# Chunk-wise transposes of the first normalised rows, an earlier start for the score projection, and moving the x2 stores to the sync engine's pipelined program

A Trainium2 kernel in raw Bass, reviewed for correctness before it was run.

## The reference

~~~python
import numpy as np
import jax
import jax.numpy as jnp
def _softmax(x, axis=-1):
    return jax.nn.softmax(x, axis=axis)
def _gelu(x):
    return jax.nn.gelu(x, approximate=True)
def _silu(x):
    return jax.nn.silu(x)
def _sigmoid(x):
    return jax.nn.sigmoid(x)
def _layernorm(x, axis=-1, eps=1e-05):
    m = jnp.mean(x, axis=axis, keepdims=True)
    v = jnp.var(x, axis=axis, keepdims=True)
    return (x - m) / jnp.sqrt(v + eps)
def _scatter_add(tgt, idx, src, axis=0):
    return tgt.at[idx].add(src)
def _segment_sum(src, seg, n):
    return jax.ops.segment_sum(src, seg, n)
kernel_name = 'mk_decoder_preln_d1_seqx_r2_945b1c'
def setup_inputs(seed: int=0):
    np.random.seed(seed)
    _w = jnp.asarray
    def _rec_inputs():
        import jax
        import jax.numpy as jnp
        _rk = jax.random.key(seed)
        x = -0.0002928 + 1 * jax.random.normal(jax.random.fold_in(_rk, 1), (4, 1024, 512), jnp.float32)
        _lenS = 1024 - jax.random.randint(jax.random.fold_in(_rk, 7), (4,), 0, max(1, 1024 // 4) + 1, jnp.int32)
        _lenS2 = 64 - jax.random.randint(jax.random.fold_in(_rk, 8), (4,), 0, max(1, 64 // 4) + 1, jnp.int32)
        _ctx_1024P = jax.random.normal(jax.random.fold_in(_rk, 11), (4, 16, 512), jnp.float32)
        _ctx_1024c = jax.random.dirichlet(jax.random.fold_in(_rk, 511), 0.3 * jnp.ones((16,), jnp.float32), (4, 64))
        _ctx_1024t = jnp.einsum('bsk,bkd->bsd', _ctx_1024c, _ctx_1024P)
        _ctx_1024t = _ctx_1024t * jax.lax.rsqrt(jnp.mean(jnp.square(_ctx_1024t)) + 1e-12) * 0.953939
        ctx_1024 = -1.39393e-06 + 0.999914 * (_ctx_1024t + 0.3 * jax.random.normal(jax.random.fold_in(_rk, 611), (4, 64, 512), jnp.float32))
        _validS = jnp.arange(1024)[None, :] < _lenS[:, None]
        _validS2 = jnp.arange(64)[None, :] < _lenS2[:, None]
        _causal = jnp.tril(jnp.ones((1024, 1024), dtype=bool))
        mask_Bx1xSxS2_ik1 = jnp.where(jnp.broadcast_to(_validS2[:, None, None, :], (4, 1, 1024, 64)), 1, 0).astype(jnp.int32)
        return (x, ctx_1024, mask_Bx1xSxS2_ik1)
    x, ctx_1024, mask_Bx1xSxS2_ik1 = _rec_inputs()
    def _L0_attn_setup():
        import jax, jax.numpy as jnp
        import numpy as np
        B, S, E, H, BS = (4, 2048, 512, 512, 128)
        key = jax.random.key(seed)
        k1, k2, k3, k4 = jax.random.split(key, 4)
        x = jax.random.normal(k1, (B, S, E), dtype=jnp.float32)
        W_qkv = jax.random.normal(k2, (E, 3 * H), dtype=jnp.float32) * E ** (-0.5)
        W_out = jax.random.normal(k3, (H, H), dtype=jnp.float32) * H ** (-0.5)
        b_out = jax.random.normal(k4, (H,), dtype=jnp.float32) * 0.01
        return {'x': x, 'W_qkv': W_qkv, 'W_out': W_out, 'b_out': b_out}
    _L0_attn_all = _L0_attn_setup()
    _L0_attn_in = {k: v for k, v in _L0_attn_all.items() if k in ('W_qkv', 'W_out', 'b_out')}
    del _L0_attn_all
    def _L0_xattn_setup():
        import jax, jax.numpy as jnp
        import numpy as np
        HIDDEN = 512
        HEADS = 16
        HEAD_DIM = HIDDEN // HEADS
        SCALE = HEAD_DIM ** (-0.5)
        NEG_INF = -1000000000.0
        def _split_heads(x):
            B, S, _ = x.shape
            return x.reshape(B, S, HEADS, HEAD_DIM).transpose(0, 2, 1, 3)
        key = jax.random.key(seed)
        ks = jax.random.split(key, 12)
        B, Sq, Sk = (2, 1024, 1024)
        inp = {'query': jax.random.normal(ks[0], (B, Sq, HIDDEN), jnp.float32), 'key': jax.random.normal(ks[1], (B, Sk, HIDDEN), jnp.float32), 'value': jax.random.normal(ks[2], (B, Sk, HIDDEN), jnp.float32), 'mask': jax.random.randint(ks[3], (B, 1, Sq, Sk), 0, 2, jnp.int32), 'Wq': jax.random.normal(ks[4], (HIDDEN, HIDDEN), jnp.float32) * 0.02, 'bq': jax.random.normal(ks[5], (HIDDEN,), jnp.float32) * 0.02, 'Wk': jax.random.normal(ks[6], (HIDDEN, HIDDEN), jnp.float32) * 0.02, 'bk': jax.random.normal(ks[7], (HIDDEN,), jnp.float32) * 0.02, 'Wv': jax.random.normal(ks[8], (HIDDEN, HIDDEN), jnp.float32) * 0.02, 'bv': jax.random.normal(ks[9], (HIDDEN,), jnp.float32) * 0.02, 'Wo': jax.random.normal(ks[10], (HIDDEN, HIDDEN), jnp.float32) * 0.02}
        return inp
    _L0_xattn_all = _L0_xattn_setup()
    _L0_xattn_in = {k: v for k, v in _L0_xattn_all.items() if k in ('Wq', 'bq', 'Wk', 'bk', 'Wv', 'bv', 'Wo')}
    del _L0_xattn_all
    def _L0_ffn_setup():
        import jax, jax.numpy as jnp
        import numpy as np
        N_EMBD = 512
        N_STATE = 2048
        key = jax.random.key(seed)
        k_x, k_w1, k_b1, k_w2, k_b2 = jax.random.split(key, 5)
        x = jax.random.normal(k_x, (4, 1024, N_EMBD), dtype=jnp.float32)
        w1 = jax.random.normal(k_w1, (N_EMBD, N_STATE), dtype=jnp.float32) * (1.0 / np.sqrt(N_EMBD))
        b1 = jax.random.normal(k_b1, (N_STATE,), dtype=jnp.float32) * 0.02
        w2 = jax.random.normal(k_w2, (N_STATE, N_EMBD), dtype=jnp.float32) * (1.0 / np.sqrt(N_STATE))
        b2 = jax.random.normal(k_b2, (N_EMBD,), dtype=jnp.float32) * 0.02
        return {'x': x, 'w1': w1, 'b1': b1, 'w2': w2, 'b2': b2}
    _L0_ffn_all = _L0_ffn_setup()
    _L0_ffn_in = {k: v for k, v in _L0_ffn_all.items() if k in ('w1', 'b1', 'w2', 'b2')}
    del _L0_ffn_all
    return {'x': x, 'ctx_1024': ctx_1024, 'mask_Bx1xSxS2_ik1': mask_Bx1xSxS2_ik1, 'L0_attn_W_qkv': _L0_attn_in['W_qkv'], 'L0_attn_W_out': _L0_attn_in['W_out'], 'L0_attn_b_out': _L0_attn_in['b_out'], 'L0_xattn_Wq': _L0_xattn_in['Wq'], 'L0_xattn_bq': _L0_xattn_in['bq'], 'L0_xattn_Wk': _L0_xattn_in['Wk'], 'L0_xattn_bk': _L0_xattn_in['bk'], 'L0_xattn_Wv': _L0_xattn_in['Wv'], 'L0_xattn_bv': _L0_xattn_in['bv'], 'L0_xattn_Wo': _L0_xattn_in['Wo'], 'L0_ffn_w1': _L0_ffn_in['w1'], 'L0_ffn_b1': _L0_ffn_in['b1'], 'L0_ffn_w2': _L0_ffn_in['w2'], 'L0_ffn_b2': _L0_ffn_in['b2']}
def reference(x, ctx_1024, mask_Bx1xSxS2_ik1, L0_attn_W_qkv, L0_attn_W_out, L0_attn_b_out, L0_xattn_Wq, L0_xattn_bq, L0_xattn_Wk, L0_xattn_bk, L0_xattn_Wv, L0_xattn_bv, L0_xattn_Wo, L0_ffn_w1, L0_ffn_b1, L0_ffn_w2, L0_ffn_b2):
    import jax
    import jax.numpy as jnp
    def _L0_attn_ref(x, W_qkv, W_out, b_out):
        import jax, jax.numpy as jnp
        import numpy as np
        B, S, E, H, BS = (4, 2048, 512, 512, 128)
        b, s, e = x.shape
        h = W_out.shape[1]
        nb = s // BS
        qkv = x @ W_qkv
        q, k, v = jnp.split(qkv, 3, axis=-1)
        def blk(t):
            return t.reshape(b, nb, BS, h)
        scale = h ** (-0.5)
        scores = jnp.einsum('bnqd,bnkd->bnqk', blk(q), blk(k)) * scale
        causal = jnp.tril(jnp.ones((BS, BS), dtype=bool))
        scores = jnp.where(causal, scores, -jnp.inf)
        scores = scores - jnp.max(scores, axis=-1, keepdims=True)
        p = jnp.exp(scores)
        p = p / (jnp.sum(p, axis=-1, keepdims=True) + 1e-06)
        out = jnp.einsum('bnqk,bnkd->bnqd', p, blk(v)).reshape(b, s, h)
        return out @ W_out.T + b_out
    def _L0_xattn_ref(query, key, value, mask, Wq, bq, Wk, bk, Wv, bv, Wo):
        import jax, jax.numpy as jnp
        import numpy as np
        HIDDEN = 512
        HEADS = 16
        HEAD_DIM = HIDDEN // HEADS
        SCALE = HEAD_DIM ** (-0.5)
        NEG_INF = -1000000000.0
        def _split_heads(x):
            B, S, _ = x.shape
            return x.reshape(B, S, HEADS, HEAD_DIM).transpose(0, 2, 1, 3)
        B, Sq, _ = query.shape
        q = _split_heads(query @ Wq.T + bq)
        k = _split_heads(key @ Wk.T + bk)
        v = _split_heads(value @ Wv.T + bv)
        scores = jnp.einsum('bhqd,bhkd->bhqk', q, k) * SCALE
        scores = jnp.where(mask == 0, NEG_INF, scores)
        attn = jax.nn.silu(scores)
        out = jnp.einsum('bhqk,bhkd->bhqd', attn, v)
        out = out.transpose(0, 2, 1, 3).reshape(B, Sq, HIDDEN)
        return out @ Wo.T
    def _L0_ffn_ref(x, w1, b1, w2, b2):
        import jax, jax.numpy as jnp
        import numpy as np
        N_EMBD = 512
        N_STATE = 2048
        h = jax.nn.gelu(jnp.einsum('bse,eh->bsh', x, w1) + b1, approximate=False)
        return jnp.einsum('bsh,he->bse', h, w2) + b2
    x = x + _L0_attn_ref(_layernorm(x, axis=-1), L0_attn_W_qkv, L0_attn_W_out, L0_attn_b_out)
    x = x + _L0_xattn_ref(_layernorm(x, axis=-1), ctx_1024, ctx_1024, mask_Bx1xSxS2_ik1, L0_xattn_Wq, L0_xattn_bq, L0_xattn_Wk, L0_xattn_bk, L0_xattn_Wv, L0_xattn_bv, L0_xattn_Wo)
    x = x + _L0_ffn_ref(_layernorm(x, axis=-1), L0_ffn_w1, L0_ffn_b1, L0_ffn_w2, L0_ffn_b2)
    return x
_drawn_inputs = setup_inputs
def setup_inputs(seed=0):
    import zlib
    import numpy as np
    out = dict(_drawn_inputs(seed))
    spreads = {}
    factors = {'L0_attn_b_out': 6.182, 'L0_xattn_bq': 3.485, 'L0_ffn_b1': 5.32, 'L0_ffn_b2': 3.717}
    for name, (base, spread) in spreads.items():
        noise = np.random.default_rng([zlib.crc32(name.encode()), seed]).standard_normal(out[name].shape)
        drawn = base * np.exp(spread * noise) if base else spread * noise
        out[name] = jnp.asarray(drawn.astype(out[name].dtype))
    for name, factor in factors.items():
        out[name] = (out[name] * factor).astype(out[name].dtype)
    return out
~~~

## The kernel before

This version passed the check below.

Parts that the change does not touch are left out, as marked.

~~~python
import concourse.bass as bass
from concourse import mybir
from contextlib import ExitStack
P = 128
BATCH, SEQ, E = 4, 1024, 512
EC = E // P
TILE = 512
NB = TILE // P
TILES = BATCH * SEQ // TILE
TILES_PER_BATCH = SEQ // TILE
KEYS = 64
HEADS, HEAD_DIM = 16, 32
PAIRS = HEADS // 2
HEADS_PER_CHUNK = P // HEAD_DIM
FF = 2048
FC = FF // P
LN_EPS = 1e-5
DEN_EPS = 1e-6
SELF_SCALE = float(E) ** -0.5
CROSS_SCALE = float(HEAD_DIM) ** -0.5
MASKED = -3.0e38
STAGES = 3
VALUE_BANK = (1, 2, 3, 4)
SELF_BANK = (0, 7)
SCORE_BANK = (0, 1, 2, 3, 5, 6, 7, 0)
OUT_BANK = (3, 4, 5, 1)
BLOCK_BANK = (6, 7, 0, 2)
PROJ_BANK = (3, 4, 5, 1)
FIRST_BANK = (4, 5, 6, 7)
LN3_BANK = (7, 5, 6, 4)
def decoder_layer_program(nc, x, ctxT, mask, wqkvT, woutT, b_out, xwqT, bq, xwkT, bk, xwvT, bv, xwoT,
                          w1, b1, w2, b2, out):
    fp32, fp32r, i32 = mybir.dt.float32, mybir.dt.float32r, mybir.dt.int32
    ALU, ACT, AX = mybir.AluOpType, mybir.ActivationFunctionType, mybir.AxisListType
    def product(pe, out_ap, lhs, rhs, start, stop):
        pe.matmul(out_ap, lhs[1], rhs[0], start=start, stop=False)
        pe.matmul(out_ap, lhs[0], rhs[1], start=False, stop=False)
# ... lines 38 to 44 left out
    x2_dram = nc.dram_tensor("x2_dram", (TILES * NB, P, E), fp32).ap()
    keys_dram = nc.dram_tensor("keys_dram", (BATCH, P, EC * KEYS), fp32).ap()
    values_dram = nc.dram_tensor("values_dram", (BATCH, P, E), fp32).ap()
    whole = ExitStack()
    with whole:
        def names(stack):
            def sb(name, shape, dt=fp32):
                return stack.enter_context(nc.sbuf_tensor(name, shape, dt))
            def pair(name, shape):
                return sb(name + "_hi", shape, fp32r), sb(name + "_lo", shape, fp32r)
            def sem(name):
                return stack.enter_context(nc.semaphore(name))
            return sb, pair, sem
        def at(hl, *index):
            return tuple(part[(slice(None),) + index] for part in hl)
        sb, pair, sem = names(whole)
        bank = [whole.enter_context(nc.psum_tensor(f"bank{i}", [P, TILE], fp32)) for i in range(8)]
# ... lines 62 to 100 left out
        def norm_rows(dve, rows_of, mv, rstd, ln, t):
            dve.wait_ge(ln[3], t + 1)
            for i in range(NB):
                dve.tensor_scalar(zn[:, i, :], rows_of(i), mv[:, i, 0:1], rstd[:, i:i + 1],
                                  ALU.subtract, ALU.mult).then_inc(ln[4], 1)
        def transposed_rows(pe, ready, t, i, to_bank, done):
            pe.wait_ge(ready, NB * t + i + 1)
            for c in range(EC):
                last = pe.transpose(bank[to_bank][:, cols(c)], zn[:, i, cols(c)], ident[:, :])
            last.then_inc(done, 1)
        def transpose_high(act, i, from_bank, done, made, t):
            act.wait_ge(done, NB * t + i + 1)
            act.activation(zT[0][:, :, cols(i)], chunks(bank[from_bank][:, :]), ACT.Copy).then_inc(made, 1)
        def transpose_low(dve, i, from_bank, hi_made, made, t):
            dve.wait_ge(hi_made, NB * t + i + 1)
            dve.tensor_tensor(zT[1][:, :, cols(i)], chunks(bank[from_bank][:, :]), f(zT[0][:, :, cols(i)]),
                              ALU.subtract).then_inc(made, 1)
        def load_ff_weights(sp, c):
            s = c % STAGES
            sp.dma_start(w1_raw[:, s, :, :], w1[:, cols(c)].rearrange("(c p) n -> p c n", p=P)
                         ).then_inc(w1_loaded[s], 16)
            sp.dma_start(w2_raw[:, s, :], w2[cols(c), :]).then_inc(w2_loaded[s], 16)
        def load_x2(sp, t, slot, i):
            sp.dma_start(resid[:, slot, i, :], x2_dram[t * NB + i, :, :]).then_inc(x2_loaded[i], 16)
        layer = ExitStack()
        with layer:
            sb, pair, sem = names(layer)
# ... lines 128 to 137 left out
            kv_stored = sem("kv_stored")
            def load_x(sp, t, i):
                sp.dma_start(x_in[:, i, :], x_blocks[t * NB + i, :, :]).then_inc(x_loaded[i], 16)
            setup = ExitStack()
            with setup:
                sb, pair, sem = names(setup)
                RAWS, PARTS = 2 * NB, 8
# ... lines 145 to 162 left out
                CHUNKS = [wqkvT[h * E + c * P:h * E + (c + 1) * P, :] for c in range(EC) for h in (0, 1)]
# ... lines 164 to 166 left out
                FOLDED = 24
                TARGET = [at(part, n % PARTS) for n in range(FOLDED)]
                TARGET += [at(w, c) for w in (wq, wo) for c in range(EC)]
                with nc.Block() as block:
# ... lines 171 to 192 left out
                    def _(act):
                        def split_high(n):
                            act.wait_ge(raw_loaded[n % RAWS], 16 * (n // RAWS + 1))
                            if PARTS <= n < FOLDED:
                                act.wait_ge(part_used, (n - PARTS) // 2 + 1)
                            act.activation(TARGET[n][0], raw(n), ACT.Copy).then_inc(split_hi, 1)
                        def evacuate_high(hl, banks, done, made):
                            act.wait_ge(done, 1)
                            for m in range(EC):
                                act.activation(hl[0][:, m, :], bank[banks + m][:, :], ACT.Copy).then_inc(made, 1)
                        for n in range(8):
                            split_high(n)
# ... lines 205 to 213 left out
                        evacuate_high(wvo, 4, wvo_done, wvo_hi)
                        for n in range(24, 32):
                            split_high(n)
                        act.wait_ge(bias_loaded, 64)
                        act.wait_ge(keys_done, 1)
                        for m in range(EC):
                            act.activation(keysT[:, :, m, :], bank[m][:, 0:BATCH * KEYS].rearrange(
                                "p (b k) -> p b k", b=BATCH), ACT.Identity, bias=bk_col[:, m:m + 1]
                                ).then_inc(keys_out, 1)
                        for i in range(NB):
                            transpose_high(act, i, i, z1T_done, z1T_hi, 0)
                    @block.vector
                    def _(dve):
                        def split_low(n):
                            dve.wait_ge(split_hi, n + 1)
                            dve.tensor_tensor(TARGET[n][1], raw(n), f(TARGET[n][0]), ALU.subtract
                                              ).then_inc(split_lo, 1)
                        def evacuate_low(hl, banks, hi, made):
                            for m in range(EC):
                                dve.wait_ge(hi, m + 1)
                                dve.tensor_tensor(hl[1][:, m, :], bank[banks + m][:, :], f(hl[0][:, m, :]),
                                                  ALU.subtract).then_inc(made, 1)
                        for n in range(8):
                            split_low(n)
                        for d in range(2):
                            dve.wait_ge(ctx_hi, d + 1)
                            dve.tensor_tensor(ctx2[1][:, :, :, d, :], ctx_raw[:, :, :, :],
                                              f(ctx2[0][:, :, :, d, :]), ALU.subtract).then_inc(ctx_lo, 1)
                        for n in range(8, 16):
                            split_low(n)
# ... lines 244 to 247 left out
                        for i in range(NB):
                            dve.wait_ge(x_loaded[i], 16)
                        norm_stats(dve, lambda i: x_in[:, i, :], mv1, ln1, 0)
                        norm_rows(dve, lambda i: x_in[:, i, :], mv1, rstd1, ln1, 0)
                        dve.wait_ge(bias_loaded, 64)
                        dve.wait_ge(values_done, 1)
                        for b in range(BATCH):
                            dve.tensor_tensor(values[:, b, :], bank[4 + b][:, :], bv_row[:, :], ALU.add
                                              ).then_inc(values_out, 1)
                        for i in range(NB):
                            transpose_low(dve, i, i, z1T_hi, z1T_lo, 0)
                    @block.gpsimd
                    def _(pool):
                        pool.memset(ident[:, :], 0.0).then_inc(filled, 1)
                        pool.memset(causal[:, :], 0.0).then_inc(filled, 1)
                        pool.memset(minus_half[:, :], -0.5).then_inc(filled, 1)
                        for part_ in (kb_hi, kb_lo, *vb):
                            pool.memset(f(part_[:, :, :]), 0.0).then_inc(filled, 1)
                        pool.wait_ge(filled, 7)
                        pool.affine_select(out=ident[:, :], in_=ident[:, :], compare_op=ALU.not_equal, fill=1.0,
# ... lines 268 to 275 left out
                        pool.wait_ge(shaped, 2)
                        pool.wait_ge(split_lo_pool, len(CHUNKS) - FOLDED)
                    @block.tensor
                    def _(pe):
                        def fold(first_chunk, banks, done):
                            for c in range(EC):
                                n = first_chunk + 2 * c
                                pe.wait_ge(split_lo, n + 2)
                                for m in range(EC):
                                    last = product(pe, bank[banks + m][:, :], at(part, n % PARTS, cols(m)),
                                                   at(part, (n + 1) % PARTS), c == 0, c == EC - 1)
                                last.then_inc(part_used if c < EC - 1 else done, 1)
                                if c == EC - 1:
                                    pe.wait_ge(done, 1)
# ... lines 290 to 294 left out
                        for c in range(EC):
                            pe.wait_ge(split_lo, 16 + c + 1)
                            for m in range(EC):
                                last = product(pe, bank[m][:, 0:BATCH * KEYS], at(part, (16 + c) % PARTS, cols(m)),
                                               at(ctx2, c, slice(None), 0), c == 0, c == EC - 1)
                        last.then_inc(keys_done, 1)
                        pe.wait_ge(wvo_lo, EC)
                        for c in range(EC):
                            pe.wait_ge(split_lo, 20 + c + 1)
                            for b in range(BATCH):
                                last = product(pe, bank[4 + b][:, :], at(ctx2, c, b), at(part, (20 + c) % PARTS),
                                               c == 0, c == EC - 1)
                        last.then_inc(values_done, 1)
                        pe.wait_ge(shaped, 2)
                        pe.wait_ge(keys_out, EC)
                        for i in range(NB):
                            transposed_rows(pe, z1_ready, 0, i, i, z1T_done)
            both = ExitStack()
            with both:
                sb, pair, sem = names(both)
                yv = pair("yv", [P, EC, TILE])
                qo = pair("qo", [P, EC, TILE])
                HALVES = cols(0, P // 2), cols(1, P // 2)
                attn = pair("attn", [P, 4, TILE])
                act_in = sb("act_in", [P, 3, TILE])
                mask_i = sb("mask_i", [P, TILE], i32)
# ... lines 321 to 339 left out
                BLOCKS, SECOND = [], []
# ... lines 341 to 346 left out
                for h in range(HEADS_PER_CHUNK):
                    r = cols(h % 2, KEYS)
                    BLOCKS.append((
                        tuple(v[r, :, :].rearrange("p (m o) n -> p m o n", o=2)[:, :, h // 2, cols(h, HEAD_DIM)]
                              for v in vb),
                        values_now[r, :].rearrange("p (m h e) -> p m h e", m=EC, e=HEAD_DIM)[:, :, h, :]))
                def self_scores(i, part_):
                    return bank[SELF_BANK[i // 2]][:, :].rearrange(
                        "p (i s n) -> p i s n", i=2, s=2)[:, i % 2, part_, :]
                def pipeline(engine, step):
                    step(0, None, 0)
                    step(1, 0, 1)
                    with engine.Fori(0, (TILES - 2) // 2) as n:
                        for u in range(2):
                            step(2 * n + u + 2, 2 * n + u + 1, u)
                    step(None, TILES - 1, 0)
                def first(t):
                    return isinstance(t, int) and t == 0
                with nc.Block() as block:
                    @block.sync
                    def _(sp):
                        def load_mask(t):
                            for d in range(2):
                                sp.dma_start(mask_i[d * KEYS:(d + 1) * KEYS, :], mask[t, :, :]
                                             ).then_inc(mask_loaded, 16)
                        def load_kv(t):
                            batch = t // TILES_PER_BATCH
                            sp.dma_start(keys_now[:, :, :].rearrange("p c k -> p (c k)"), keys_dram[batch, :, :]
                                         ).then_inc(kv_loaded, 16)
                            sp.dma_start(values_now[:, :], values_dram[batch, :, :]).then_inc(kv_loaded, 16)
                        sp.wait_ge(kv_stored, 32)
                        load_kv(0)
                        load_mask(0)
                        with sp.Fori(0, TILES - 1) as t:
                            for i in range(NB):
                                sp.wait_ge(x1_ready, NB * t + i + 1)
                                load_x(sp, t + 1, i)
                            sp.wait_ge(kv_ready, len(BLOCKS) * (t + 1))
                            load_kv(t + 1)
                            sp.wait_ge(s2_masked, PAIRS * (t + 1))
                            load_mask(t + 1)
                        for i in range(NB):
                            sp.wait_ge(x1_ready, NB * (TILES - 1) + i + 1)
                            sp.dma_start(x_in[:, i, :], x2_dram[i, :, :]).then_inc(x_loaded[i], 16)
                        for c in range(STAGES):
                            load_ff_weights(sp, c)
                    @block.gpsimd
                    def _(pool):
                        def silu_low(b, j):
                            pool.wait_ge(attn_full, PAIRS * b + j + 1)
                            pool.tensor_tensor(attn[1][:, j % 4, :], act_in[:, j % 3, :], f(attn[0][:, j % 4, :]),
                                               ALU.subtract).then_inc(attn_lo, 1)
                        def step(a, b, par):
                            if a is not None and not first(a):
                                norm_rstd(pool, mv1, ve1, rstd1, ln1, a)
# ... lines 402 to 406 left out
                            if a is not None:
                                pool.wait_ge(z1_ready, NB * (a + 1))
                                for i in range(NB):
                                    pool.tensor_tensor(x_in[:, i, :], x_in[:, i, :], bout_row[:, :], ALU.add
# ... lines 411 to 418 left out
                    def _(act):
                        def y_high(a, m):
                            act.wait_ge(y_done, EC * a + m + 1)
                            act.activation(yv[0][:, m, :], bank[4 + m][:, :], ACT.Copy).then_inc(y_hi, 1)
                        def v_high(a, i):
                            act.wait_ge(v_done, NB * a + i + 1)
                            act.activation(yv[0][:, i, :], bank[VALUE_BANK[i]][:, :], ACT.Copy).then_inc(v_hi, 1)
                        def o_high(b, m):
                            act.wait_ge(o_done, EC * b + m + 1)
                            act.activation(qo[0][:, m, :], bank[OUT_BANK[m]][:, :], ACT.Copy).then_inc(o_hi, 1)
                        def silu(b, j):
                            act.wait_ge(s2_masked, PAIRS * b + j + 1)
                            act.activation(attn[0][:, j % 4, :], act_in[:, j % 3, :], ACT.Silu)
                            act.activation(act_in[:, j % 3, :], act_in[:, j % 3, :], ACT.Silu
                                           ).then_inc(attn_full, 1)
                        def step(a, b, par):
                            if b is not None:
                                act.wait_ge(kv_loaded, 32 * (b + 1))
                                for hi, source in SECOND + [(hi, source) for (hi, _), source in BLOCKS]:
                                    act.activation(hi, source, ACT.Copy).then_inc(kv_hi, 1)
                                for m in range(EC):
                                    act.wait_ge(q_done, EC * b + m + 1)
                                    for n, r in enumerate(HALVES):
                                        act.activation(qo[n][r, m, :], bank[m][r, :], ACT.Identity,
                                                       bias=bq_col[r, m:m + 1]).then_inc(q_hi, 1)
                            if a is not None and not first(a):
                                for i in range(NB):
                                    transpose_high(act, i, 4 + i, z1T_done, z1T_hi, a)
                            if b is not None:
                                for j in range(4):
                                    silu(b, j)
                            if a is not None:
                                for m in range(EC):
                                    y_high(a, m)
                                act.wait_ge(s1_bias, a + 1)
                                for i in range(NB):
                                    act.activation(prob[:, i, :], prob[:, i, :], ACT.Exp, bias=nbias[:, i:i + 1],
# ... lines 456 to 467 left out
                            if a is not None:
                                act.wait_ge(pT_done, a + 1)
                                act.activation(probT[0][:, :], bank[1][:, :], ACT.Copy).then_inc(pT_hi, 1)
                            if b is not None:
                                silu(b, 6)
                                silu(b, 7)
                            if a is not None:
                                v_high(a, 2)
                                v_high(a, 3)
                            if b is not None:
                                o_high(b, 2)
                                o_high(b, 3)
                            if a is not None:
                                for i in range(NB):
                                    transpose_high(act, i, BLOCK_BANK[i], z2T_done, z2T_hi, a)
                            if b is not None:
                                for i in range(NB):
                                    act.wait_ge(x2_ready, NB * b + i + 1)
                                    act.dma_start(x2_dram[b * NB + i, :, :], resid[:, 1 - par, i, :]
                                                  ).then_inc(x2_stored[i], 16)
                        act.wait_ge(kv_stored, 32)
                        pipeline(act, step)
                    @block.vector
                    def _(dve):
                        def low(hl, m, from_bank, hi_made, made, value):
                            dve.wait_ge(hi_made, value)
                            dve.tensor_tensor(hl[1][:, m, :], bank[from_bank][:, :], f(hl[0][:, m, :]),
                                              ALU.subtract).then_inc(made, 1)
                        def v_low(a, i):
                            low(yv, i, VALUE_BANK[i], v_hi, v_lo, NB * a + i + 1)
                        def o_low(b, m):
                            low(qo, m, OUT_BANK[m], o_hi, o_lo, EC * b + m + 1)
                        def q_low(b, m):
                            for n, r in enumerate(HALVES):
                                dve.wait_ge(q_hi, 2 * (EC * b + m) + n + 1)
                                dve.scalar_tensor_tensor(qo[n][HALVES[1 - n], m, :], bank[m][r, :],
                                                         bq_col[r, m:m + 1], f(qo[n][r, m, :]), ALU.add,
                                                         ALU.subtract).then_inc(q_lo, 1)
                        def mask_scores(b, j):
                            dve.wait_ge(s2_done, PAIRS * b + j + 1)
                            if j >= 3:
                                dve.wait_ge(attn_lo, PAIRS * b + j - 2)
                            dve.scalar_tensor_tensor(act_in[:, j % 3, :], bank[SCORE_BANK[j]][:, :], CROSS_SCALE,
                                                     mask_f[:, :], ALU.mult, ALU.mult).then_inc(s2_masked, 1)
                        def x1_rows(i, par):
                            return resid[:, par, i, :]
                        def step(a, b, par):
                            if a is not None and not first(a):
                                for i in range(NB):
                                    dve.wait_ge(x_loaded[i], 16 * (a + 1))
                                dve.nop(nofuse=True)
                                norm_stats(dve, lambda i: x_in[:, i, :], mv1, ln1, a)
                            if a is None:
                                for i in range(NB):
                                    dve.wait_ge(x_loaded[i], 16 * (TILES + 1))
                                norm_stats(dve, lambda i: x_in[:, i, :], mv3, ln3, 0)
                            if b is not None:
                                dve.wait_ge(mask_loaded, 32 * (b + 1))
                                dve.tensor_scalar(mask_f[:, :], mask_i[:, :], 0.0, None, ALU.not_equal
                                                  ).then_inc(mask_ready, 1)
                                dve.wait_ge(kv_hi, len(SECOND + BLOCKS) * (b + 1))
                                for (hi, lo), source in BLOCKS:
                                    dve.tensor_tensor(lo, source, f(hi), ALU.subtract).then_inc(kv_ready, 1)
                                q_low(b, 0)
                                q_low(b, 1)
                            if a is not None and not first(a):
                                dve.wait_ge(z2T_done, NB * a)
                                norm_rows(dve, lambda i: x_in[:, i, :], mv1, rstd1, ln1, a)
                            if a is None:
                                dve.wait_ge(z2T_done, NB * TILES)
                                norm_rows(dve, lambda i: x_in[:, i, :], mv3, rstd3, ln3, 0)
                            if b is not None:
                                q_low(b, 2)
                                q_low(b, 3)
                            if a is not None and not first(a):
                                for i in range(NB):
                                    transpose_low(dve, i, 4 + i, z1T_hi, z1T_lo, a)
                            if b is not None:
                                dve.wait_ge(mask_ready, b + 1)
                                for j in range(4):
                                    mask_scores(b, j)
                            if a is not None:
                                for m in range(EC):
                                    low(yv, m, 4 + m, y_hi, y_lo, EC * a + m + 1)
                                for i in range(NB):
                                    if i % 2 == 0:
# ... lines 554 to 589 left out
                            if a is not None:
# ... lines 591 to 593 left out
                                for i in range(NB):
                                    dve.wait_ge(pv_done, NB * a + i + 1)
                                    if b is not None and not first(b):
                                        dve.wait_ge(x2_stored[i], 16 * b)
                                    dve.tensor_tensor(x1_rows(i, par), bank[BLOCK_BANK[i]][:, :], x_in[:, i, :],
                                                      ALU.add).then_inc(x1_ready, 1)
                                dve.wait_ge(x1_ready, NB * (a + 1))
                                dve.nop(nofuse=True)
                                for i in range(NB):
                                    if b is not None and i >= 2:
                                        o_low(b, i)
                                    dve.bn_stats(stats[:, i, :], x1_rows(i, par)).then_inc(ln2[0], 1)
                                dve.wait_ge(ln2[0], NB * (a + 1))
                                dve.nop(nofuse=True)
# ... lines 608 to 613 left out
                            def second_residual(i):
                                dve.wait_ge(proj_done, NB * b + i + 1)
                                dve.tensor_tensor(resid[:, 1 - par, i, :], bank[PROJ_BANK[i]][:, :],
                                                  resid[:, 1 - par, i, :], ALU.add).then_inc(x2_ready, 1)
                            if b is not None:
                                for i in range(3):
# ... lines 620 to 628 left out
                    def _(pe):
                        def project(to_bank, lhs, rhs, done):
                            for c in range(EC):
                                last = product(pe, bank[to_bank][:, :], lhs(c), rhs(c), c == 0, c == EC - 1)
                            last.then_inc(done, 1)
                        def value_rows(i):
                            project(VALUE_BANK[i], lambda c: at(zT, c, cols(i)), lambda c: at(wvo, c), v_done)
# ... lines 636 to 642 left out
                        def cross_output(b, m):
                            pe.wait_ge(attn_lo, PAIRS * b + 2 * m + 2)
                            for n in range(2):
                                j = 2 * m + n
                                last = product(pe, bank[OUT_BANK[m]][:, :], at(vb, j), at(attn, j % 4),
                                               n == 0, n == 1)
                            last.then_inc(o_done, 1)
                        def output_rows(b, i):
                            for c in range(EC):
                                if i == 0 and c > 0:
                                    pe.wait_ge(o_lo, EC * b + c + 1)
                                last = product(pe, bank[PROJ_BANK[i]][:, :], at(qo, c, cols(i)), at(wo, c),
                                               c == 0, c == EC - 1)
                            last.then_inc(proj_done, 1)
                        def step(a, b, par):
                            if b is not None:
                                pe.wait_ge(z2T_lo, NB * (b + 1))
                                for m in range(EC):
                                    if m == 1 and not first(b):
                                        pe.wait_ge(x2_ready, NB * b)
                                    project(m, lambda c: at(wq, c, cols(m)), lambda c: at(zT, c), q_done)
                            if a is not None and not first(a):
                                for i in range(NB):
                                    transposed_rows(pe, z1_ready, a, i, 4 + i, z1T_done)
                            if b is not None:
                                pe.wait_ge(kv_ready, len(BLOCKS) * (b + 1))
                                for m in range(2):
                                    pe.wait_ge(q_lo, 2 * (EC * b + 2 * m + 2))
                                    cross_scores(m)
                            if a is not None:
                                pe.wait_ge(z1T_lo, NB * (a + 1))
                                for m in range(EC):
                                    project(4 + m, lambda c: at(wqk, c, cols(m)), lambda c: at(zT, c), y_done)
                                if b is not None:
                                    pe.wait_ge(s2_masked, PAIRS * b + 4)
                                value_rows(0)
                                pe.wait_ge(y_lo, EC * (a + 1))
                                for i in range(NB):
                                    for c in range(EC):
                                        pe.matmul(self_scores(i, slice(None)), yv[0][:, c, cols(i)],
                                                  zT_parts[:, :, c, cols(i)], start=c == 0, stop=False)
                                        last = pe.matmul(self_scores(i, 1), yv[1][:, c, cols(i)],
                                                         zT[0][:, c, cols(i)], start=False, stop=c == EC - 1)
                                    if i % 2 == 1:
                                        last.then_inc(s1_done, 1)
                                value_rows(1)
                            else:
                                for i in range(NB):
                                    transposed_rows(pe, z3_ready, 0, i, FIRST_BANK[i], z3T_done)
                                pe.wait_ge(s2_masked, PAIRS * b + 4)
                            if b is not None:
                                if a is None:
# ... lines 695 to 704 left out
                            if a is not None:
                                pe.wait_ge(prob_ready, NB * (a + 1))
                                pe.wait_ge(v_lo, NB * a + 2)
                                for i in range(NB):
                                    last = pe.transpose(bank[1][:, cols(i)], prob[:, i, :], ident[:, :])
                                last.then_inc(pT_done, 1)
                                if b is not None:
                                    pe.wait_ge(o_lo, EC * b + 2)
# ... lines 713 to 715 left out
                                if b is not None:
                                    pe.wait_ge(s2_masked, PAIRS * (b + 1))
                                for i in range(NB):
                                    if i >= 2:
# ... lines 720 to 734 left out
        with feed:
# ... lines 736 to 747 left out
            DOWNS = FC - 1
            def feed_tiles(engine, step):
                step(0, True, 0)
                with engine.Fori(0, (TILES - 2) // 2) as n:
# ... lines 752 to 756 left out
            with nc.Block() as block:
                @block.sync
                def _(sp):
                    def step(t, more, par):
                        if splits_weights(t):
                            sp.dma_start(b1_col[:, :], b1).then_inc(b_loaded, 16)
                            sp.dma_start(b2_row[:, :], b2.partition_broadcast(P)).then_inc(b_loaded, 16)
                            for i in range(NB):
                                sp.wait_ge(x2_stored[i], 16 * TILES)
                                load_x2(sp, 0, 0, i)
                            for c in range(STAGES, FC):
                                sp.wait_ge(w1_lo, c - STAGES + 1)
                                sp.wait_ge(w2_lo, c - STAGES + 1)
                                load_ff_weights(sp, c)
                                if c == 6:
# ... lines 772 to 783 left out
                    for i in range(NB):
                        sp.wait_ge(out_stored[i], 16 * TILES)
                @block.gpsimd
                def _(pool):
# ... lines 788 to 795 left out
                    def split_w2(c):
                        s = c % STAGES
                        pool.wait_ge(w2_loaded[s], 16 * (c // STAGES + 1))
                        pool.tensor_copy(w2p[0][:, c, :], w2_raw[:, s, :]).then_inc(w2_hi, 1)
                        pool.wait_ge(w2_hi, c + 1)
                        pool.tensor_tensor(w2p[1][:, c, :], w2_raw[:, s, :], f(w2p[0][:, c, :]), ALU.subtract
                                           ).then_inc(w2_lo, 1)
                    def step(t, more, par):
                        if splits_weights(t):
                            for c in range(FC):
# ... lines 806 to 814 left out
                def _(act):
                    def split_w1(c):
                        act.wait_ge(w1_loaded[c % STAGES], 16 * (c // STAGES + 1))
                        act.activation(w1p[0][:, :, cols(c)], w1_raw[:, c % STAGES, :, :], ACT.Copy
                                       ).then_inc(w1_hi, 1)
                    def step(t, more, par):
                        for c in range(FC):
                            if splits_weights(t) and c + 2 < FC:
# ... lines 823 to 915 left out
def kernel(x, ctx_1024, mask_Bx1xSxS2_ik1, L0_attn_W_qkv, L0_attn_W_out, L0_attn_b_out, L0_xattn_Wq, L0_xattn_bq,
# ... lines 917 to 934 left out
    for name, value in laid_out.items():
        a = np.ascontiguousarray(value)
        arrays[f"in_{name}"] = a
        args.append(nc.dram_tensor(f"in_{name}", a.shape, mybir.dt.from_np(a.dtype), kind="ExternalInput").ap())
    args.append(nc.dram_tensor("out_dram", (BATCH, SEQ, E), mybir.dt.float32, kind="ExternalOutput").ap())
# ... lines 940 to 943 left out
~~~

## The change

The first layer norm's transposes are regrouped by feature chunk, one PSUM bank per chunk. The scalar and vector engines then evacuate whole contiguous chunks, and the tensor engine can start the first quarter of each y product as soon as its chunk is split. The x2 stores leave the scalar engine's queue and join the sync engine's loads, which now follow the same two-tile pipeline with the last two tiles peeled. On the vector engine the first two q low parts move behind the normalised rows, so the transposes can start sooner.

~~~diff
--- before.py
+++ after.py
@@ -114,8 +114,21 @@
         def transpose_low(dve, i, from_bank, hi_made, made, t):
             dve.wait_ge(hi_made, NB * t + i + 1)
             dve.tensor_tensor(zT[1][:, :, cols(i)], chunks(bank[from_bank][:, :]), f(zT[0][:, :, cols(i)]),
                               ALU.subtract).then_inc(made, 1)
+        def transposed_chunks(pe, t, first_bank):
+            pe.wait_ge(z1_ready, NB * (t + 1))
+            for c in range(EC):
+                for i in range(NB):
+                    last = pe.transpose(bank[first_bank + c][:, cols(i)], zn[:, i, cols(c)], ident[:, :])
+                last.then_inc(z1T_done, 1)
+        def chunk_high(act, t, c, first_bank):
+            act.wait_ge(z1T_done, EC * t + c + 1)
+            act.activation(zT[0][:, c, :], bank[first_bank + c][:, :], ACT.Copy).then_inc(z1T_hi, 1)
+        def chunk_low(dve, t, c, first_bank):
+            dve.wait_ge(z1T_hi, EC * t + c + 1)
+            dve.tensor_tensor(zT[1][:, c, :], bank[first_bank + c][:, :], f(zT[0][:, c, :]), ALU.subtract
+                              ).then_inc(z1T_lo, 1)
         def load_ff_weights(sp, c):
             s = c % STAGES
             sp.dma_start(w1_raw[:, s, :, :], w1[:, cols(c)].rearrange("(c p) n -> p c n", p=P)
                          ).then_inc(w1_loaded[s], 16)
@@ -219,10 +232,10 @@
                         for m in range(EC):
                             act.activation(keysT[:, :, m, :], bank[m][:, 0:BATCH * KEYS].rearrange(
                                 "p (b k) -> p b k", b=BATCH), ACT.Identity, bias=bk_col[:, m:m + 1]
                                 ).then_inc(keys_out, 1)
-                        for i in range(NB):
-                            transpose_high(act, i, i, z1T_done, z1T_hi, 0)
+                        for c in range(EC):
+                            chunk_high(act, 0, c, 0)
                     @block.vector
                     def _(dve):
                         def split_low(n):
                             dve.wait_ge(split_hi, n + 1)
@@ -253,10 +266,10 @@
                         dve.wait_ge(values_done, 1)
                         for b in range(BATCH):
                             dve.tensor_tensor(values[:, b, :], bank[4 + b][:, :], bv_row[:, :], ALU.add
                                               ).then_inc(values_out, 1)
-                        for i in range(NB):
-                            transpose_low(dve, i, i, z1T_hi, z1T_lo, 0)
+                        for c in range(EC):
+                            chunk_low(dve, 0, c, 0)
                     @block.gpsimd
                     def _(pool):
                         pool.memset(ident[:, :], 0.0).then_inc(filled, 1)
                         pool.memset(causal[:, :], 0.0).then_inc(filled, 1)
@@ -306,10 +319,9 @@
                                                c == 0, c == EC - 1)
                         last.then_inc(values_done, 1)
                         pe.wait_ge(shaped, 2)
                         pe.wait_ge(keys_out, EC)
-                        for i in range(NB):
-                            transposed_rows(pe, z1_ready, 0, i, i, z1T_done)
+                        transposed_chunks(pe, 0, 0)
             both = ExitStack()
             with both:
                 sb, pair, sem = names(both)
                 yv = pair("yv", [P, EC, TILE])
@@ -352,14 +364,16 @@
                         values_now[r, :].rearrange("p (m h e) -> p m h e", m=EC, e=HEAD_DIM)[:, :, h, :]))
                 def self_scores(i, part_):
                     return bank[SELF_BANK[i // 2]][:, :].rearrange(
                         "p (i s n) -> p i s n", i=2, s=2)[:, i % 2, part_, :]
-                def pipeline(engine, step):
+                def pipeline(engine, step, peeled=0):
                     step(0, None, 0)
                     step(1, 0, 1)
-                    with engine.Fori(0, (TILES - 2) // 2) as n:
+                    with engine.Fori(0, (TILES - 2 - peeled) // 2) as n:
                         for u in range(2):
                             step(2 * n + u + 2, 2 * n + u + 1, u)
+                    for t in range(TILES - peeled, TILES):
+                        step(t, t - 1, t % 2)
                     step(None, TILES - 1, 0)
                 def first(t):
                     return isinstance(t, int) and t == 0
                 with nc.Block() as block:
@@ -376,21 +390,31 @@
                             sp.dma_start(values_now[:, :], values_dram[batch, :, :]).then_inc(kv_loaded, 16)
                         sp.wait_ge(kv_stored, 32)
                         load_kv(0)
                         load_mask(0)
-                        with sp.Fori(0, TILES - 1) as t:
-                            for i in range(NB):
-                                sp.wait_ge(x1_ready, NB * t + i + 1)
-                                load_x(sp, t + 1, i)
-                            sp.wait_ge(kv_ready, len(BLOCKS) * (t + 1))
-                            load_kv(t + 1)
-                            sp.wait_ge(s2_masked, PAIRS * (t + 1))
-                            load_mask(t + 1)
-                        for i in range(NB):
-                            sp.wait_ge(x1_ready, NB * (TILES - 1) + i + 1)
-                            sp.dma_start(x_in[:, i, :], x2_dram[i, :, :]).then_inc(x_loaded[i], 16)
-                        for c in range(STAGES):
-                            load_ff_weights(sp, c)
+                        def step(a, b, par):
+                            if a is not None and b is not None:
+                                sp.wait_ge(kv_ready, len(BLOCKS) * (b + 1))
+                                load_kv(b + 1)
+                                sp.wait_ge(s2_masked, PAIRS * (b + 1))
+                                load_mask(b + 1)
+                            if a is None:
+                                for c in range(STAGES):
+                                    load_ff_weights(sp, c)
+                            elif isinstance(a, int) and a == TILES - 1:
+                                for i in range(NB):
+                                    sp.wait_ge(x1_ready, NB * a + i + 1)
+                                    sp.dma_start(x_in[:, i, :], x2_dram[i, :, :]).then_inc(x_loaded[i], 16)
+                            else:
+                                for i in range(NB):
+                                    sp.wait_ge(x1_ready, NB * a + i + 1)
+                                    load_x(sp, a + 1, i)
+                            if b is not None:
+                                for i in range(NB):
+                                    sp.wait_ge(x2_ready, NB * b + i + 1)
+                                    sp.dma_start(x2_dram[b * NB + i, :, :], resid[:, 1 - par, i, :]
+                                                 ).then_inc(x2_stored[i], 16)
+                        pipeline(sp, step, peeled=2)
                     @block.gpsimd
                     def _(pool):
                         def silu_low(b, j):
                             pool.wait_ge(attn_full, PAIRS * b + j + 1)
@@ -441,10 +465,10 @@
                                     for n, r in enumerate(HALVES):
                                         act.activation(qo[n][r, m, :], bank[m][r, :], ACT.Identity,
                                                        bias=bq_col[r, m:m + 1]).then_inc(q_hi, 1)
                             if a is not None and not first(a):
-                                for i in range(NB):
-                                    transpose_high(act, i, 4 + i, z1T_done, z1T_hi, a)
+                                for c in range(EC):
+                                    chunk_high(act, a, c, 4)
                             if b is not None:
                                 for j in range(4):
                                     silu(b, j)
                             if a is not None:
@@ -479,13 +503,8 @@
                                 o_high(b, 3)
                             if a is not None:
                                 for i in range(NB):
                                     transpose_high(act, i, BLOCK_BANK[i], z2T_done, z2T_hi, a)
-                            if b is not None:
-                                for i in range(NB):
-                                    act.wait_ge(x2_ready, NB * b + i + 1)
-                                    act.dma_start(x2_dram[b * NB + i, :, :], resid[:, 1 - par, i, :]
-                                                  ).then_inc(x2_stored[i], 16)
                         act.wait_ge(kv_stored, 32)
                         pipeline(act, step)
                     @block.vector
                     def _(dve):
@@ -527,22 +546,20 @@
                                                   ).then_inc(mask_ready, 1)
                                 dve.wait_ge(kv_hi, len(SECOND + BLOCKS) * (b + 1))
                                 for (hi, lo), source in BLOCKS:
                                     dve.tensor_tensor(lo, source, f(hi), ALU.subtract).then_inc(kv_ready, 1)
-                                q_low(b, 0)
-                                q_low(b, 1)
                             if a is not None and not first(a):
                                 dve.wait_ge(z2T_done, NB * a)
                                 norm_rows(dve, lambda i: x_in[:, i, :], mv1, rstd1, ln1, a)
                             if a is None:
                                 dve.wait_ge(z2T_done, NB * TILES)
                                 norm_rows(dve, lambda i: x_in[:, i, :], mv3, rstd3, ln3, 0)
                             if b is not None:
-                                q_low(b, 2)
-                                q_low(b, 3)
+                                for m in range(EC):
+                                    q_low(b, m)
                             if a is not None and not first(a):
-                                for i in range(NB):
-                                    transpose_low(dve, i, 4 + i, z1T_hi, z1T_lo, a)
+                                for c in range(EC):
+                                    chunk_low(dve, a, c, 4)
                             if b is not None:
                                 dve.wait_ge(mask_ready, b + 1)
                                 for j in range(4):
                                     mask_scores(b, j)
@@ -661,19 +678,23 @@
                                     if m == 1 and not first(b):
                                         pe.wait_ge(x2_ready, NB * b)
                                     project(m, lambda c: at(wq, c, cols(m)), lambda c: at(zT, c), q_done)
                             if a is not None and not first(a):
-                                for i in range(NB):
-                                    transposed_rows(pe, z1_ready, a, i, 4 + i, z1T_done)
+                                transposed_chunks(pe, a, 4)
                             if b is not None:
                                 pe.wait_ge(kv_ready, len(BLOCKS) * (b + 1))
                                 for m in range(2):
                                     pe.wait_ge(q_lo, 2 * (EC * b + 2 * m + 2))
                                     cross_scores(m)
                             if a is not None:
-                                pe.wait_ge(z1T_lo, NB * (a + 1))
-                                for m in range(EC):
-                                    project(4 + m, lambda c: at(wqk, c, cols(m)), lambda c: at(zT, c), y_done)
+                                for m, c in [(m, 0) for m in range(EC)] + [(m, c) for m in range(EC)
+                                                                           for c in range(1, EC)]:
+                                    if c == 0:
+                                        pe.wait_ge(z1T_lo, EC * a + m + 1)
+                                    last = product(pe, bank[4 + m][:, :], at(wqk, c, cols(m)), at(zT, c),
+                                                   c == 0, c == EC - 1)
+                                    if c == EC - 1:
+                                        last.then_inc(y_done, 1)
                                 if b is not None:
                                     pe.wait_ge(s2_masked, PAIRS * b + 4)
                                 value_rows(0)
                                 pe.wait_ge(y_lo, EC * (a + 1))
~~~

## The check

The check is the build for the chip, then a run in the instruction-level simulator with its race detector on. The run must end, and the outputs must be finite and agree with the reference within bounds. The ways it can end:

A. it passes
B. a data race: two accesses to the same memory (SBUF, PSUM or DRAM) that nothing orders, a PSUM bank conflict among them
C. a semaphore race: a wait that different increments can meet, or an increment or clear that is not ordered with a wait and can change what the wait sees
D. deadlock or hang: instructions wait on each other for ever, whether the build finds the cycle, the simulator stops, or the run times out
E. NaN or inf turns up in an output or on the way
F. wrong values: finite, but they differ from the reference by more than the check allows
G. a read of memory that was never written or still holds another tile's data, or an access out of bounds
H. the build refuses the kernel: no space, an operand or instruction that the hardware rules do not allow, or a check of the builder such as low-precision accumulation
I. the chip stops the program with an error

## The review, before the run

**Layout.** The old path wrote `bank[to_bank][:, cols(c)]` from `zn[:, i, cols(c)]` and spread it to `zT[.][:, :, cols(i)]`. The new path writes `bank[first_bank + c][:, cols(i)]` and copies to `zT[.][:, c, :]`. Both put feature p of chunk c, token 128i+n, at `zT[p, c, 128i+n]`. All four chunks are written, so no part of `zT` stays unwritten.

**Counts.** `z1T_done`, `z1T_hi` and `z1T_lo` rise by EC = 4 per tile, and NB is also 4. Any unshown wait for a whole tile keeps its value. Each of the three has one incrementing engine.

**Early y products.** These reuse banks 4–7 while later chunks are still being read.
- Product (m, 0) overwrites bank 4+m after `pe.wait_ge(z1T_lo, EC * a + m + 1)`.
- `chunk_low` m waits for `z1T_hi`, so that count means both readers of bank 4+m have finished.
- Of banks 4–7, ACT and DVE can only be in banks 5–7 while PE writes bank 4.
- Products with c ≥ 1 and `value_rows` follow the m = 3 wait, so all of `zT` is ready.
- The four open accumulation groups lie in four banks. The Trainium skill's PSUM page says a starting matmul clears flags only within its own bank, so none disturbs another.
- `y_done` still rises in order of m.

**Reuse of zT, zn and banks 4–7.**
- The q products that read `zT` precede the transposes on PE, and `chunk_high` waits for those transposes.
- PE has already waited for `z2T_lo`, and for `x2_ready` at m == 1, before it writes banks 4–7. This frees the block and projection banks.
- The last `chunk_low` implies all `zn` reads are done before the second norm rewrites it.
- In setup, `keys_out` guards banks 0–3.

**DVE reorder.** `norm_rows` needs `z2T_done` from the previous step and the pool's rstd. Neither depends on `q_low`. PE needs `z1_ready` before `cross_scores`, and DVE supplies it first. ACT issues all q high parts before `chunk_high`. No cycle arises. The a-is-None step has the same shape.

**Sync program.** TILES = 8 and peeled = 2, so the steps are 0, 1, loop 2–5, peeled 6 and 7, then None. `u` and `t % 2` give the same parity.
- `load_kv` and `load_mask` cover 1–7.
- `load_x` covers 1–7, and a = 7 is a Python int, so it takes the `x2_dram` branch.
- Stores cover b = 0–7 from slot `1 - par`, which is b % 2.
- The wait order matches DVE's: kv, masks, x1, x2.
- The x1 rows of tile a wait for `x2_stored[i] >= 16*b`, that is tiles up to b−1. Sync issued those in earlier steps, so there is no deadlock.
- Store b follows `x2_ready`, which DVE raises after that wait, so its increments cannot satisfy the wait early. The last two stores may overlap, but the only later wait is for the full 16*TILES.
- The reload of tile 0 from `x2_dram` is ordered through `x1_ready` of tile 7, which follows `x2_stored >= 96`.

**ACT without its x2_ready wait.** This place deserves the least trust, because ACT can now enter the next step before the residuals finish.
- It rewrites the key and value high parts. `o_high(b, 3)` already waited for `o_done`, which follows every PE read of `vb` and the keys.
- It rewrites `qo` after `q_done`. That comes after `output_rows` in PE order, and after `o_lo` for DVE's reads.
- `attn` for j < 4 is covered by the same `o_done`, which follows `attn_lo`.
- It may read bank 0 while DVE reads projection bank 1. These are disjoint, and PE writes bank 1 only after `x2_ready`.

**Build.** The dynamic DRAM indices on the sync engine have the form ACT already used. The floor division by TILES_PER_BATCH was already there. More dynamic transfers per loop body leave a small risk over registers.

**Numerics.** The accumulation order over c is unchanged.

Chances: A 90, B 4, C 1, D 2, E 0.5, F 1, G 0.5, H 1, I 0.
Forecast: A

## The result

The version passed the check.

## Which parts matter

Each of these was run through the same check:

- the change without its part at lines 356 to 392 (from `def pipeline(engine, step):`) of the kernel before: deadlocked ("DeadlockException: Deadlock detected! / simulate(): machine quiescent with 45 timeline(s) still parked — deadlock: /   core 0 I-1174: parked on SemWait { wait: SyncWait { sync_type: semaphore, id: 136, ant_name: Some("z2T_done"), wait_mode: sem_ge_reg, wait_value: None, wait_reg: Some("Activation_tmp_1082") }, receive_overhead_ns: 8 }")
- the change without its part at lines 445 to 487 (from `for i in range(NB):`) of the kernel before: failed with a data race ("RaceCondition: Single-core race (core 0) / READ(zT) without proper synchronization with prior op WRITE(zT) which is Activation instruction #89, but this READ is only synchronized with Activation instructions through #88. / Prior Instruction I-1160 : ACT Activation wait:S[z1T_done]>=6 out=[dt.float32r@zT_set+128:[[4096, 128], [512, 4], [1, 128]]] in=[dt.float32@bank5_set:[[512, 128], [1, 512]], 0, 1, 0] func=ActivationFunctionType.Copy  update:S[z1T_hi]++1")

## Why

**Shape of the transposes.** Three engines had to change granularity together. PE now fills one bank per feature chunk with `pe.transpose(bank[first_bank + c][:, cols(i)], zn[:, i, cols(c)], ident[:, :])`. ACT copies that bank to `zT[0][:, c, :]`, and DVE subtracts after `dve.wait_ge(z1T_hi, EC * t + c + 1)`.

The second run with a part left out shows the dependence. That part gives ACT back `transpose_high(act, i, 4 + i, z1T_done, z1T_hi, a)` in the layer loop. The reported write waits for `S[z1T_done]>=6`, which is `NB * t + i + 1` for t = 1, i = 1. It covers a 128-column strip in each of the four chunks.

`chunk_low` for t = 1, c = 0 waits only for 5, yet reads all 512 columns of chunk 0. That fits "only synchronized with Activation instructions through #88", although the tool does not print the reader's line. Tile 0 uses `chunk_high` in setup, so t = 1 is the first mismatch. EC and NB are both 4, so the totals agree and only the meaning of each count differs. The same left-out part also puts the ACT stores back; the run stopped at `zT` and says nothing about them.

**Banks 4 to 7.** The first y product of bank 4+m follows `pe.wait_ge(z1T_lo, EC * a + m + 1)`. For a ≥ 1 that count comes after both reads of the bank (tile 0 was transposed in banks 0 to 3), and for every a it also covers chunk 0. Every product with c ≥ 1 stands after the m = 3 wait, so all chunks are ready. A wait on `z1T_hi` there would let PE write while DVE reads (not run). The four open accumulation groups use four banks. The Trainium skill's page "PSUM — Partial Sum Buffer" says a starting matmul clears flags only in its own bank and the quadrants it writes.

**The x2 stores.** DVE reuses a residual slot after `dve.wait_ge(x2_stored[i], 16 * b)`. Sync issues the stores of tiles up to b−1 in earlier steps, and store b waits for `x2_ready`, which DVE raises later in its own step. A wait for `16 * (b + 1)` would close a cycle (not run).

The first run with a part left out removes the sync stores while ACT's stay deleted. In code order, DVE's `x2_stored` wait comes before its x1 rows and the statistics of the second norm. ACT's `transpose_high(act, i, BLOCK_BANK[i], z2T_done, z2T_hi, a)` depends on PE transposes of that norm. No shown line then raises `x2_stored`. `step(1, 0, 1)` skips the wait because `first(b)` holds, so the first trip, with a = 2 and b = 1, asks for 16 and never gets it. ACT parked on `z2T_done` with a register-held value fits this; the tool line does not print the DVE wait. It is a wait without an increment, not a cycle.

**Peeling.** With TILES = 8 and `peeled=2`, sync runs 0, 1, 2–5, 6, 7, None. Tile 7 is then a Python int and takes the `x2_dram` branch. With `peeled=0`, the loop would ask `load_x` for tile 8. With `peeled=1`, the floor division would skip step 6. Neither was run. The reload of tile 0 follows `x1_ready` of tile 7, hence `x2_stored` at 96.

**ACT running ahead.** ACT no longer waits for `x2_ready`. Its wait for `o_done` before `o_high(b, 3)`, and its later waits for `q_done`, cover the key, value, `qo` and `attn` buffers that the review names, as far as the shown lines go. No run isolates this; only the pass of the whole bears on it.

**Not settled.** The move of `q_low`, the early y products and the peeling were not left out singly. Nothing shown measures speed.

## On a chip

The pass leaves timing open: no time is shown, and the gain from shorter waits and from moving the stores to the sync engine was not measured. The Trainium skill's page "ScalarE: Activation LUTs" reports measured `exp` errors of up to 165 ULP on trn2 over [1, 2), and nothing shown says how the simulator's `Exp` and `Silu` compare with that.

## The review in hindsight

The forecast was right. Two steps decided it. One was working out that `z1T_lo` at `EC * a + m + 1` lies behind both readers of bank 4+m. The other was counting the stores: "The x1 rows of tile a wait for `x2_stored[i] >= 16*b`, that is tiles up to b−1." Both runs with a part left out fail on chains the review traced: one at the transposes, by the tool's own line, and the other, as far as the code shows, at the `x2_stored` counts.

The place it trusted least, ACT without its `x2_ready` wait, was closed by naming a wait for each buffer it listed. No separate run tests that place, so the whole pass is its only confirmation.

One real weakness is small. The Counts paragraph says that because NB is also 4, "Any unshown wait for a whole tile keeps its value." That is true for whole-tile waits. The review did not add that equal totals hide a mixed granularity, where one engine still counts rows and another counts chunks. The second left-out run fails in exactly that way. The review's Layout paragraph and its reading of `chunk_low` show that all three engines were changed, so the verdict did not suffer.

## What to carry to other kernels

When a producer's unit of work changes, check every engine on the chain for the region each count now stands for, not only for the total: here rows and chunks both number four, and leaving one engine on rows gave a race. When a DMA moves to another engine's queue, find every wait on its completion semaphore and confirm that some queue still raises it before the first trip that waits; the run without the sync part deadlocked. Where a loop's last trip needs a different branch, check with numbers that the peeled trips are plain integers and that the floor division loses no step.
